# A change to a kernel

A Trainium2 kernel in raw Bass. Each change is traced through the code before it is run; then its result is given, and at the end why.

## The inputs

From the reference program:

~~~python
kernel_name = 'mk_lm_tower_d1_tok_ids256_r4_a9478b'
~~~

The reference program's inputs, by name, type and shape:

~~~text
x: int32 [128, 128]
L0_tok_emb_table: float32 [25001, 64]
L0_tok_geo_table: float32 [25001, 64]
L0_tok_visit_table: float32 [25001, 24]
L0_tok_w_item: float32 [64, 64]
L0_tok_b_item: float32 [64]
L0_tok_w_geo: float32 [64, 64]
L0_tok_b_geo: float32 [64]
L0_tok_w_visit: float32 [24, 64]
L0_tok_b_visit: float32 [64]
L0_tok_w_fuse: float32 [192, 64]
L0_tok_b_fuse: float32 [64]
L0_tok_ln_gamma: float32 [64]
L0_tok_ln_beta: float32 [64]
L0_attn_Wq: float32 [64, 64]
L0_attn_bq: float32 [64]
L0_attn_Wk: float32 [64, 64]
L0_attn_bk: float32 [64]
L0_attn_Wv: float32 [64, 64]
L0_attn_bv: float32 [64]
L0_attn_Wo: float32 [64, 64]
L0_attn_bo: float32 [64]
L0_ffn_attention_mask: float32 [8, 1, 1, 1024]
L0_ffn_wr: float32 [64, 1]
L0_ffn_br: float32 [1]
L0_ffn_w1: float32 [64, 256]
L0_ffn_b1: float32 [256]
L0_ffn_w2: float32 [256, 64]
L0_ffn_b2: float32 [64]
~~~

## The kernel

This version passes the check below. Parts that the changes do not touch are left out, as marked.

~~~python
from contextlib import ExitStack
import concourse.bass as bass
from concourse import mybir
F32 = mybir.dt.float32
F32R = mybir.dt.float32r
BF16 = mybir.dt.bfloat16
I32 = mybir.dt.int32
ALU = mybir.AluOpType
ACT = mybir.ActivationFunctionType
AX = mybir.AxisListType.X
P = 128
D = 64
VD = 24
FEAT = 2 * D + VD
HEADS = 4
HD = D // HEADS
VC = 32
HID = 4 * D
GB = 4
NG = P // GB
GT = GB * P
ROW = P // HEADS
KEEP = P // 2 - 1
LN_EPS = 1e-5
SCALE = HD ** -0.5
LOWEST = -3.0e38
FIRST = 4
TAIL = P - GB * 4
PARTS = ((0, TAIL), (TAIL, P))
DVE_SUMS = ((0, 16), (16, 8), (24, 16), (40, 8), (48, 8), (56, 8), (TAIL, 8), (P - GB, GB))
POOL_SUMS = ((64, 8), (72, 8), (80, 8), (88, 8), (96, 8), (104, 8), (TAIL + 8, 4))
ACT_SCALES = (2, 5)
STORES = "DPDDPDDPPPDPDPD"
SPLIT_ROUNDS = 4
_COLS = [
# ... lines 36 to 45 left out
PACKED = _at
def build(nc, ids, table, packed, out):
    with ExitStack() as ctx:
        def sb(name, shape, dt=F32):
            return ctx.enter_context(nc.sbuf_tensor(name, shape, dt))
        def sem(name):
            return ctx.enter_context(nc.semaphore(name))
# ... lines 53 to 58 left out
        ones = sb("ones", [P, P])
        g_tenth = sb("g_tenth", [P, D])
        b_tenth = sb("b_tenth", [P, D])
        ids_sb = sb("ids_sb", [P, P], I32)
        idx_all = sb("idx_all", [P, P], I32)
        valid = sb("valid", [P, P])
        R = sb("R", [P, P, D])
        Y = sb("Y", [P, P, D])
        W = sb("W", [P, P])
        idx = [sb(f"idx{p}", [P, GB], I32) for p in range(2)]
        G = [sb(f"G{p}", [P, GB, FEAT]) for p in range(2)]
        gv = sb("gv", [P, GB, VD])
        ig_in = sb("ig_in", [P, GT])
        vi_in = sb("vi_in", [P, P])
        cat = sb("cat", [P, GT])
        catv = sb("catv", [P, 2 * P])
        fused = sb("fused", [P, 2 * P])
        st1, st2, st3 = (sb(f"st{n}", [P, GB, 6]) for n in (1, 2, 3))
        mv1, mv2, mv3 = (sb(f"mv{n}", [P, GB, 2]) for n in (1, 2, 3))
        ve1, ve2, ve3 = (sb(f"ve{n}", [P, GB]) for n in (1, 2, 3))
        rs1, rs2, rs3 = (sb(f"rs{n}", [P, GB]) for n in (1, 2, 3))
        rm1 = sb("rm1", [P, GB])
        minus_half = sb("minus_half", [P, GB])
        t1 = sb("t1", [P, GB, D])
        u = sb("u", [P, GB, D])
        u0 = sb("u0", [P, GB, D])
        x2 = sb("x2", [P, GB, D])
        x2t = sb("x2t", [P, 2 * P])
        q_s = [sb(f"q_s{p}", [P, GT]) for p in range(2)]
        k_s = [sb(f"k_s{p}", [P, GT]) for p in range(2)]
        V = [sb(f"V{p}", [P, GB, HEADS, VC]) for p in range(2)]
        neg_max = sb("neg_max", [P, P])
        max_t = sb("max_t", [GB * HEADS, P])
        prob = sb("prob", [P, GB, HEADS, P])
        pv_t = sb("pv_t", [P, GT])
        rsum = sb("rsum", [P, GB, HEADS])
        o = sb("o", [P, GB, P], BF16)
        o_t = sb("o_t", [P, GT], BF16)
        x3 = sb("x3", [P, GB, D])
        x3t = sb("x3t", [P, 2 * P])
        xw = sb("xw", [P, GB, D])
        hid = sb("hid", [P, 2, GT])
        wt_rank = sb("wt_rank", [P, P])
        left = sb("left", [P, P])
        top = sb("top", [P, 8])
        over = sb("over", [P, P])
        equal = sb("equal", [P, P])
        order = sb("order", [P, P])
        room = sb("room", [P, 1])
        coef_t = sb("coef_t", [P, P])
        coef = sb("coef", [P, P])
        psum = ctx.enter_context(nc.psum_tensor("psum", [P, 8, 512], F32))
        bank = [psum[:, n, :] for n in range(8)]
        ids_in = sem("ids_in")
        consts_in = sem("consts_in")
        consts_ready = sem("consts_ready")
        zeros_ready = sem("zeros_ready")
        ids_ready = sem("ids_ready")
        gathered = [sem(f"gathered{p}") for p in range(2)]
        S = {n: sem(n) for n in (
            "idx_ready", "gv_ready", "gt_ready", "vt_ready", "gt_out", "vt_out", "ig_ready",
            "vi_ready",
            "cat_ready", "catv_ready", "fu_ready", "fused_ready", "ft_ready",
            "st1_ready", "mv1_ready", "ve1_ready", "rs1_ready", "rm1_ready", "t1_ready",
            "u0_ready", "u_ready", "h1_ready", "st2_ready", "mv2_ready",
            "ve2_ready", "rs2_ready", "x2_ready",
            "xt_ready", "x2t_ready", "q_ready", "k_ready", "v_ready",
            "qs_ready", "ks_ready", "v_out",
            "s_ready", "max_ready", "mt_ready", "max_t_ready", "max_row_in", "st_ready",
            "prob_ready", "pv_ready", "pvt_out", "pb_ready", "rsum_ready", "o_ready", "ot_ready", "o_t_ready", "wo_ready",
            "h2_ready", "st3_ready", "mv3_ready", "ve3_ready", "rs3_ready", "x3_ready",
            "xw_ready", "w_ready", "r_ready", "x3t_ready", "x3t_out", "f1_ready",
            "hid_ready", "f2_ready", "y_ready",
# ... lines 132 to 139 left out
        def wait(eng, name, per, g, k=None, alone=False):
            k = per if k is None else k
            if type(g) is int:
                if g < 0:
                    return
                if g >= NG:
                    g, k = NG - 1, per
            eng.wait_ge(S[name], g * per + k)
            if alone and type(g) is not int:
                eng.sem_inc(passed, 1)
        def ends(eng, name, per, g, k=None, alone=False):
            if type(g) is int:
                wait(eng, name, per, g, k, alone)
        def on(g):
            return type(g) is not int or 0 <= g < NG
        def of(tile, g):
            return tile[:, bass.ds(g * GB, GB)]
        def pipeline(eng, step, ahead=2):
            turns = (NG - ahead - FIRST) // 2
            for i in range(-2, FIRST):
                step(i, i % 2, i // 2)
            with eng.Fori(0, turns) as t:
                for odd in range(2):
                    step(t * 2 + (FIRST + odd), odd, t + FIRST // 2)
            for i in range(FIRST + 2 * turns, NG + 2):
                step(i, i % 2, i // 2)
        def late(i):
            return type(i) is int and i >= NG
        def ffn_bank(d):
            return 1 if late(d + 1) else 6
        Q_BANKS, K_BANKS = (3, 4), (1, 2)
        def two_banks(banks, part=0):
            first, last = banks
            return psum[:, first:last + 1, part * 2 * P:(part + 1) * 2 * P]
        def by_row(tile):
            return tile.rearrange("p (r n) -> p r n", r=2)
        def slot(s):
            at = s % 2 * 2 + s // 2
            return slice(at * P, (at + 1) * P), at
        def wo_bank(e):
            return bank[3] if late(e + 1) else bank[6]
        block = ctx.enter_context(nc.Block())
        @block.sync
        def _(sp):
            sp.dma_start(ids_sb[:, :], ids).then_inc(ids_in, 16)
            sp.dma_start(wt[:, :], packed).then_inc(consts_in, 16)
            sp.wait_ge(zeros_ready, 3)
            def step(i, odd, half):
                c = i
                if on(c):
                    wait(sp, "max_t_ready", 1, c)
                    sp.dma_start(q_s[odd][HD:P:ROW, :].rearrange("h (b q) -> h b q", b=GB),
                                 max_t[:, :]).then_inc(S["max_row_in"], 16)
            pipeline(sp, step)
            def store(first, count):
                sp.dma_start(out[first:first + count, :, :].rearrange("b t d -> t b d"),
                             R[:, first:first + count, :]).then_inc(stored, 16)
            n_dve = n_pool = 0
            for who in STORES:
                if who == "D":
                    sp.wait_ge(summed, n_dve + 1)
                    store(*DVE_SUMS[n_dve])
                    n_dve += 1
                else:
                    sp.wait_ge(pool_summed, n_pool + 1)
                    store(*POOL_SUMS[n_pool])
                    n_pool += 1
            sp.wait_ge(stored, 16 * len(STORES))
        @block.gpsimd
        def _(pool):
            def fetch(g, par):
                wait(pool, "idx_ready", 1, g, alone=True)
                wait(pool, "gt_ready", 1, g - 2, alone=True)
                wait(pool, "gv_ready", 1, g - 2, alone=True)
                wait(pool, "u_ready", 1, g - 2, alone=True)
                for b in range(GB):
                    pool.indirect_dma_start(
                        G[par][:, b, :], None, table,
                        bass.IndirectOffsetOnAxis(ap=idx[par][:, b:b + 1], axis=0),
                    ).then_inc(gathered[par], 16)
            def rstd(ve, rs, src, dst, g):
                wait(pool, src, 1, g, alone=True)
                pool.tensor_tensor(rs[:, :], ve[:, :], minus_half[:, :], ALU.pow
                                   ).then_inc(S[dst], 1)
            def base(g, par):
                wait(pool, "h1_ready", 1, g - 1, alone=True)
                pool.tensor_tensor(
                    u0[:, :, :], of(valid, g).unsqueeze(2).to_broadcast([P, GB, D]),
                    b_tenth[:, :].unsqueeze(1).to_broadcast([P, GB, D]), ALU.mult
                ).then_inc(S["u0_ready"], 1)
                wait(pool, "u0_ready", 1, g, alone=True)
                pool.tensor_tensor(u[:, :, :], u0[:, :, :], G[par][:, :, 0:D], ALU.add
                                   ).then_inc(S["u_ready"], 1)
            def visit(g, par, g_half):
                pool.wait_ge(gathered[par], g_half * 64 + 64)
                wait(pool, "vt_ready", 1, g - 1, alone=True)
                pool.tensor_copy(gv[:, :, :], G[par][:, :, 2 * D:FEAT]).then_inc(S["gv_ready"], 1)
# ... lines 237 to 250 left out
            def add_routed(n):
                first, count = POOL_SUMS[n]
                part = slice(first, first + count)
                pool.tensor_tensor(Y[:, part, :], Y[:, part, :],
                                   coef[:, part].unsqueeze(2).to_broadcast([P, count, D]),
                                   ALU.mult).then_inc(pool_scaled, 1)
                pool.wait_ge(pool_scaled, n + 1)
                pool.tensor_tensor(R[:, part, :], R[:, part, :], Y[:, part, :], ALU.add
                                   ).then_inc(pool_summed, 1)
            def step(i, odd, half):
                a, d, nxt = i + 2, i - 2, i + 3
                if on(d):
                    rstd(ve3, rs3, "ve3_ready", "rs3_ready", d)
                if on(nxt):
                    fetch(nxt, 1 - odd)
                if on(a):
                    rstd(ve1, rs1, "ve1_ready", "rs1_ready", a)
                if on(d):
                    wait(pool, "x3_ready", 1, d, alone=True)
                    wait(pool, "w_ready", 1, d - 1, alone=True)
                    pool.tensor_tensor(xw[:, :, :], x3[:, :, :],
                                       w["wr"].unsqueeze(1).to_broadcast([P, GB, D]), ALU.mult
                                       ).then_inc(S["xw_ready"], 1)
                    pool.tensor_tensor(of(R, d), of(R, d), x3[:, :, :], ALU.add
                                       ).then_inc(S["r_ready"], 1)
                if on(nxt):
                    visit(nxt, 1 - odd, half + 1 + odd)
                    base(nxt, 1 - odd)
                if on(a):
                    rstd(ve2, rs2, "ve2_ready", "rs2_ready", a)
                if type(i) is int and i >= NG - 1:
                    pool.wait_ge(coef_ready, 1)
                    wait(pool, "y_ready", 1, TAIL // GB - 1)
                    last = len(POOL_SUMS) - 1
                    for n in (range(2, last) if i > NG else (i - NG + 1,)):
                        add_routed(n)
# ... lines 287 to 291 left out
        def _(act):
            def scale_routed(n):
                act.wait_ge(coef_ready, 1)
                wait(act, "y_ready", 1, TAIL // GB - 1)
                first, count = DVE_SUMS[n]
                for q in range(first, first + count):
                    last = act.activation(Y[:, q, :], Y[:, q, :], ACT.Copy, scale=coef[:, q:q + 1])
                last.then_inc(act_scaled, 1)
            act.wait_ge(consts_ready, 1)
            act.wait_ge(zeros_ready, 3)
            def attention_out(e):
                wait(act, "ot_ready", 1, e)
                ends(act, "wo_ready", 1, e - 1)
                act.activation(o_t[:, :], bank[5][:, 0:GT // 2].bitcast(BF16), ACT.Copy
                               ).then_inc(S["o_t_ready"], 1)
            def step(i, odd, half):
                a, b, c, e, d = i + 2, i + 1, i, i - 1, i - 2
                if on(a):
                    wait(act, "gt_ready", 1, a)
                    act.activation(ig_in[:, :], bank[4][:, :], ACT.Copy).then_inc(S["gt_out"], 1)
                    wait(act, "vt_ready", 1, a)
                    act.activation(vi_in[0:GB * VD, :], bank[5][0:GB * VD, 0:P], ACT.Copy
                                   ).then_inc(S["vt_out"], 1)
                    wait(act, "ig_ready", 1, a)
# ... lines 316 to 320 left out
                if on(e):
                    wait(act, "pv_ready", 1, e)
                    act.activation(pv_t[:, :], bank[5][:, :], ACT.Copy
                                   ).then_inc(S["pvt_out"], 1)
                if on(a):
                    wait(act, "fu_ready", 1, a)
                    ends(act, "ft_ready", 1, a - 1)
                    act.activation(fused[:, :], bank[6][:, 0:2 * P], ACT.Gelu, bias=w["b_fu"]
                                   ).then_inc(S["fused_ready"], 1)
                if on(b):
                    wait(act, "xt_ready", 1, b)
                    ends(act, "v_ready", 1, b - 1)
                    act.activation(x2t[:, :], bank[4][:, 0:2 * P], ACT.Copy).then_inc(S["x2t_ready"], 1)
                if on(c):
                    wait(act, "mt_ready", 1, c)
                    ends(act, "max_row_in", 16, c - 1)
                    act.activation(max_t[:, :], bank[0][0:GB * HEADS, 0:P], ACT.Copy
                                   ).then_inc(S["max_t_ready"], 1)
                if on(b):
                    wait(act, "q_ready", 2, b)
                    ends(act, "st_ready", HEADS, b - 2)
                    act.activation(by_row(q_s[1 - odd][:, :]), two_banks(Q_BANKS),
                                   ACT.Identity, bias=w["b_q"]).then_inc(S["qs_ready"], 1)
                if late(i):
                    scale_routed(ACT_SCALES[i - NG])
                if on(d):
                    wait(act, "x3t_ready", 1, d)
                    act.activation(x3t[:, :], bank[ffn_bank(d) + 1][:, 0:2 * P], ACT.Copy
                                   ).then_inc(S["x3t_out"], 1)
                if on(e) and late(i):
                    attention_out(e)
                if on(d):
                    ends(act, "f2_ready", 1, d - 1)
                    for m in range(2):
                        wait(act, "f1_ready", 4, d)
                        act.activation(by_row(hid[:, m, :]), two_banks((ffn_bank(d), ffn_bank(d) + 1), m),
                                       ACT.Gelu_apprx_tanh, bias=w["b_1"][:, m:m + 1]
                                       ).then_inc(S["hid_ready"], 1)
                for h in range(HEADS):
                    if on(c):
                        ends(act, "pv_ready", 1, c - 1)
                        wait(act, "st_ready", HEADS, c, h + 1)
                        act.activation(prob[:, :, h, :],
                                       bank[h].rearrange("p (b q) -> p b q", b=GB),
                                       ACT.Exp, scale=SCALE).then_inc(S["prob_ready"], 1)
                    if h == 0 and on(e) and not late(i):
                        attention_out(e)
            pipeline(act, step)
        @block.vector
        def _(dve):
            dve.wait_ge(ids_in, 16)
            dve.tensor_scalar(idx_all[:, :], ids_sb[:, :], 0, 25000, ALU.max, ALU.min
                              ).then_inc(ids_ready, 1)
            dve.tensor_scalar(valid[:, :], ids_sb[:, :], 0, None, ALU.not_equal
                              ).then_inc(ids_ready, 1)
            dve.wait_ge(ids_ready, 2)
            dve.tensor_copy(idx[0][:, :], of(idx_all, 0)).then_inc(S["idx_ready"], 1)
            dve.memset(ones[:, :], 1.0)
            dve.wait_ge(consts_in, 16)
            dve.tensor_copy(wo_part[:, 0, :], w["w_o"])
            dve.tensor_copy(ident_bf[:, :], ident)
            dve.tensor_scalar(g_tenth[:, :], w["gamma"], 0.1, None, ALU.mult)
            dve.tensor_scalar(b_tenth[:, :], w["beta"], 0.1, None, ALU.mult
                              ).then_inc(vector_step, 1)
            dve.wait_ge(vector_step, 1)
            dve.tensor_tensor(wo_rest[:, 0, :], w["w_o"], wo_part[:, 0, :], ALU.subtract
                              ).then_inc(vector_step, 1)
            dve.wait_ge(vector_step, 2)
            dve.tensor_copy(wo_part[:, 1, :], wo_rest[:, 0, :]).then_inc(vector_step, 1)
            dve.wait_ge(vector_step, 3)
            dve.tensor_tensor(wo_rest[:, 1, :], wo_rest[:, 0, :], wo_part[:, 1, :], ALU.subtract
                              ).then_inc(vector_step, 1)
            dve.wait_ge(vector_step, 4)
# ... lines 394 to 396 left out
            dve.wait_ge(zeros_ready, 3)
            def stats(src, st, done, g):
                for b in range(GB):
                    last = dve.bn_stats(st[:, b, :], src(b))
                last.then_inc(S[done], 1)
            def moments(st, mv, ve, st_done, mv_done, ve_done, g):
                wait(dve, st_done, 1, g, alone=True)
                for b in range(GB):
                    last = dve.bn_aggr(mv[:, b, :], st[:, b, :])
                last.then_inc(S[mv_done], 1)
                wait(dve, mv_done, 1, g)
                dve.tensor_scalar(ve[:, :], mv[:, :, 1], LN_EPS, None, ALU.add
                                  ).then_inc(S[ve_done], 1)
            def normalize(dst, src, mv, rs, done, g):
                for b in range(GB):
                    last = dve.tensor_scalar(dst[:, b, :], src(b), mv[:, b, 0:1], rs[:, b:b + 1],
                                             ALU.subtract, ALU.mult)
                last.then_inc(S[done], 1)
            def kept(g):
                return lambda s: R[:, bass.ds(g * GB + s, 1), :].rearrange("p b d -> p (b d)")
            ft = bank[5][:, 0:GB * D].rearrange("p (b d) -> p b d", b=GB)
            n = [setup_steps]
            def done(ins):
                n[0] += 1
                ins.then_inc(vector_step, 1)
                dve.wait_ge(vector_step, n[0])
            def take_weights(part):
                rows = slice(0, PARTS[part][1] - PARTS[part][0])
                dve.wait_ge(wT_ready, part + 1)
                done(dve.tensor_scalar(wt_rank[rows, :], bank[4 * (1 - part)][rows, 0:P],
                                       w["br"][rows, :], None, ALU.add))
            def rounds(part, r0, r1):
                rows = slice(0, PARTS[part][1] - PARTS[part][0])
                for r in range(r0, r1):
                    src = left if r else wt_rank
                    done(dve.max(top[rows, :], src[rows, :]))
                    done(dve.match_replace(left[rows, :], top[rows, :], src[rows, :], LOWEST))
            def select(part):
                rows = slice(0, PARTS[part][1] - PARTS[part][0])
                done(dve.max(top[rows, :], left[rows, :]))
                least = top[rows, KEEP % 8 - 1:KEEP % 8]
                dve.tensor_scalar(over[rows, :], wt_rank[rows, :], least, None, ALU.is_gt)
                done(dve.tensor_scalar(equal[rows, :], wt_rank[rows, :], least, None,
                                       ALU.is_equal))
                dve.tensor_reduce(room[rows, :], over[rows, :], AX, ALU.add, negate=True)
# ... lines 442 to 449 left out
            def take_coef(part):
                dve.wait_ge(cT_ready, part + 1)
                first, end = PARTS[part]
                dve.tensor_copy(coef[:, first:end], bank[4][:, 0:end - first]
                                ).then_inc(coef_ready, 1)
                dve.wait_ge(coef_ready, part + 1)
            def add_routed(n):
                first, count = DVE_SUMS[n]
                part = slice(first, first + count)
                if n in ACT_SCALES:
                    dve.wait_ge(act_scaled, ACT_SCALES.index(n) + 1)
                else:
                    dve.tensor_tensor(Y[:, part, :], Y[:, part, :],
                                      coef[:, part].unsqueeze(2).to_broadcast([P, count, D]),
                                      ALU.mult).then_inc(scaled, 1)
                    dve.wait_ge(scaled, n + 1 - sum(m < n for m in ACT_SCALES))
                dve.tensor_tensor(R[:, part, :], R[:, part, :], Y[:, part, :], ALU.add
                                  ).then_inc(summed, 1)
            def ffn_out(d):
                wait(dve, "f2_ready", 1, d)
                dve.tensor_tensor(
                    of(Y, d), bank[ffn_bank(d) + 1][:, 0:GB * D].rearrange("p (b d) -> p b d", b=GB),
                    w["b2"].unsqueeze(1).to_broadcast([P, GB, D]), ALU.add
                ).then_inc(S["y_ready"], 1)
            def maxima(c, heads):
                for h in heads:
                    wait(dve, "s_ready", HEADS, c, h + 1)
                    dve.tensor_reduce(neg_max[:, GB * h:GB * h + GB],
                                      bank[h].rearrange("p (b k) -> p b k", b=GB),
                                      AX, ALU.max, negate=True).then_inc(S["max_ready"], 1)
            def step(i, odd, half):
                a, b, c, e, d = i + 2, i + 1, i, i - 1, i - 2
                if on(i + 3):
                    dve.tensor_copy(idx[1 - odd][:, :], of(idx_all, i + 3)
                                    ).then_inc(S["idx_ready"], 1)
                if on(d):
                    wait(dve, "wo_ready", 1, d)
                    dve.tensor_tensor(of(R, d), of(R, d),
                                      wo_bank(d)[:, 0:GB * D].rearrange("p (b d) -> p b d", b=GB),
                                      ALU.add).then_inc(S["h2_ready"], 1)
                if on(b):
                    moments(st2, mv2, ve2, "st2_ready", "mv2_ready", "ve2_ready", b)
                if on(d):
                    wait(dve, "h2_ready", 1, d, alone=True)
                    stats(kept(d), st3, "st3_ready", d)
                if on(c):
                    maxima(c, (0,))
                if on(d):
                    moments(st3, mv3, ve3, "st3_ready", "mv3_ready", "ve3_ready", d)
                if on(c):
                    maxima(c, (1,))
                if type(i) is int and i == NG - 2:
                    take_weights(0)
                if on(b):
                    wait(dve, "rs2_ready", 1, b)
                    ends(dve, "xt_ready", 1, b - 1)
                    normalize(x2, kept(b), mv2, rs2, "x2_ready", b)
                if on(c):
                    maxima(c, (2, 3))
                if late(i):
                    add_routed(1 if i == NG else 4)
                if on(d):
                    wait(dve, "rs3_ready", 1, d)
                    ends(dve, "r_ready", 1, d - 1)
                    ends(dve, "x3t_ready", 1, d - 1)
                    normalize(x3, kept(d), mv3, rs3, "x3_ready", d)
                if on(e):
                    pv = bank[5][:, :].rearrange("p (b h d) -> p b h d", b=GB, h=HEADS)
                    wait(dve, "pb_ready", 1, e)
                    dve.reciprocal(rsum[:, :, :], pv[:, :, :, HD]).then_inc(S["rsum_ready"], 1)
                    wait(dve, "rsum_ready", 1, e)
                    ends(dve, "ot_ready", 1, e - 1)
                    dve.tensor_tensor(
                        o[:, :, 0:D].rearrange("p b (h d) -> p b h d", h=HEADS), pv[:, :, :, 0:HD],
                        rsum[:, :, :].unsqueeze(3).to_broadcast([P, GB, HEADS, HD]), ALU.mult
                    ).then_inc(S["o_ready"], 1)
                if on(b):
                    wait(dve, "k_ready", 2, b)
                    ends(dve, "st_ready", HEADS, b - 2)
                    dve.tensor_scalar(by_row(k_s[1 - odd][:, :]), two_banks(K_BANKS), w["b_k"],
                                      None, ALU.add).then_inc(S["ks_ready"], 1)
                if on(a):
                    wait(dve, "ft_ready", 1, a, alone=True)
                    stats(lambda s: ft[:, s, :], st1, "st1_ready", a)
                if on(a):
                    moments(st1, mv1, ve1, "st1_ready", "mv1_ready", "ve1_ready", a)
                    for s in range(GB):
                        last = dve.scalar_tensor_tensor(t1[:, s, :], ft[:, s, :], mv1[:, s, 0:1],
                                                        g_tenth[:, :], ALU.subtract, ALU.mult)
                    last.then_inc(S["t1_ready"], 1)
                if on(b):
                    wait(dve, "v_ready", 1, b)
                    ends(dve, "pv_ready", 1, b - 2)
                    dve.tensor_tensor(
                        V[1 - odd][:, :, :, 0:HD],
                        bank[4][:, 0:GB * D].rearrange("p (b h d) -> p b h d", b=GB, h=HEADS),
                        w["bv"].rearrange("p (h d) -> p h d", h=HEADS).unsqueeze(1).to_broadcast(
                            [P, GB, HEADS, HD]), ALU.add).then_inc(S["v_out"], 1)
                if on(a):
                    wait(dve, "t1_ready", 1, a, alone=True)
                    ends(dve, "u_ready", 1, a)
                    wait(dve, "rs1_ready", 1, a, alone=True)
                    dve.tensor_tensor(rm1[:, :], rs1[:, :], of(valid, a), ALU.mult
                                      ).then_inc(S["rm1_ready"], 1)
                    wait(dve, "rm1_ready", 1, a, alone=True)
                    for s in range(GB):
                        last = dve.scalar_tensor_tensor(kept(a)(s), t1[:, s, :], rm1[:, s:s + 1],
                                                        u[:, s, :], ALU.mult, ALU.add)
                    last.then_inc(S["h1_ready"], 1)
                if on(a):
                    wait(dve, "h1_ready", 1, a, alone=True)
                    stats(kept(a), st2, "st2_ready", a)
                if on(d):
                    wait(dve, "xw_ready", 1, d)
                    dve.tensor_reduce(of(W, d), xw[:, :, :], AX, ALU.add
                                      ).then_inc(S["w_ready"], 1)
                if type(i) is int and i == NG - 2:
                    rounds(0, 0, SPLIT_ROUNDS)
                if type(i) is int and i == NG - 1:
                    rounds(0, SPLIT_ROUNDS, KEEP // 8)
                    select(0)
                if type(i) is int and i == NG - 1:
                    take_coef(0)
                    wait(dve, "r_ready", 1, TAIL // GB - 1)
                    add_routed(0)
                if on(d) and not late(i):
                    ffn_out(d)
                if type(i) is int and i == NG:
                    add_routed(2)
                    add_routed(3)
# ... lines 580 to 588 left out
            ffn_out(NG - 1)
            wait(dve, "y_ready", 1, NG - 1)
            add_routed(7)
        @block.tensor
        def _(pe):
            pe.wait_ge(consts_ready, 1)
            pe.wait_ge(zeros_ready, 3)
            mm = nc.tensor.matmul
            def attention_t(e):
                ends(pe, "o_ready", 1, e)
                wait(pe, "t1_ready", 1, e + 3)
                for s in range(GB):
                    last = mm(bank[5][:, s * P // 2:(s + 1) * P // 2].bitcast(BF16),
                              o[:, s, :], ident_bf[:, :], start=True, stop=True,
                              is_transpose=True)
                last.then_inc(S["ot_ready"], 1)
            def project(e):
                wait(pe, "o_t_ready", 1, e)
                if late(e + 1):
                    ends(pe, "prob_ready", GB, e)
                else:
                    ends(pe, "hid_ready", 2, e - 1)
                for s in range(GB):
                    for n in range(3):
                        last = mm(wo_bank(e)[:, s * D:(s + 1) * D],
                                  o_t[0:D + 1, s * P:(s + 1) * P], wo_part[0:D + 1, n, :],
                                  start=(n == 0), stop=(n == 2))
                last.then_inc(S["wo_ready"], 1)
            def ffn_second(d):
                wait(pe, "hid_ready", 2, d)
                for s in range(GB):
                    for m in range(2):
                        last = mm(bank[ffn_bank(d) + 1][:, s * D:(s + 1) * D],
                                  hid[:, m, slot(s)[0]], w["w_2"][:, m * D:(m + 1) * D],
                                  start=(m == 0), stop=(m == 1))
                last.then_inc(S["f2_ready"], 1)
            def weights_t(part):
                first, end = PARTS[part]
                wait(pe, "w_ready", 1, end // GB - 1)
                wait(pe, "v_out", 1, NG - 2 + part)
                mm(bank[4 * (1 - part)][0:end - first, 0:P], W[:, first:end], ident,
                   start=True, stop=True, is_transpose=True).then_inc(wT_ready, 1)
            def coefficients(part):
                rows = slice(0, PARTS[part][1] - PARTS[part][0])
                pe.wait_ge(coefT_ready, part + 1)
                mm(bank[4][:, rows], coef_t[rows, :], ident[rows, rows],
                   start=True, stop=True, is_transpose=True).then_inc(cT_ready, 1)
            def values(odd):
                for s in range(GB):
                    for h in range(HEADS):
                        last = mm(bank[5][h * VC:(h + 1) * VC, s * P:(s + 1) * P],
                                  V[1 - odd][:, s, h, :], prob[:, slot(s)[1], h, :],
                                  start=True, stop=True, tile_position=(0, h * VC))
                last.then_inc(S["pv_ready"], 1)
            def values_back(e):
                wait(pe, "pvt_out", 1, e)
                for s in range(GB):
                    last = mm(bank[5][:, s * P:(s + 1) * P], pv_t[:, s * P:(s + 1) * P], ident,
                              start=True, stop=True, is_transpose=True)
                last.then_inc(S["pb_ready"], 1)
            def scores_t(odd, at):
                tok = slice(at * P, (at + 1) * P)
                for h in range(HEADS):
                    rows = slice(ROW * h, ROW * h + ROW)
                    last = mm(bank[h][:, tok], k_s[odd][rows, tok], q_s[odd][rows, tok],
                              start=True, stop=True, tile_position=(ROW * h, 0))
                    if at == GB - 1:
                        last.then_inc(S["st_ready"], 1)
            def step(i, odd, half):
                a, b, c, e, d = i + 2, i + 1, i, i - 1, i - 2
                if type(i) is int and i == NG - 2:
                    weights_t(0)
                if type(i) is int and i == NG + 1:
                    weights_t(1)
                if on(a):
                    pe.wait_ge(gathered[odd], (half + 1) * 64 + 64)
                    wait(pe, "v_out", 1, a - 2)
                    for s in range(GB):
                        last = mm(bank[4][:, s * P:(s + 1) * P], G[odd][:, s, 0:2 * D], ident,
                                  start=True, stop=True, is_transpose=True)
                    last.then_inc(S["gt_ready"], 1)
                if on(a):
                    wait(pe, "gv_ready", 1, a)
                    ends(pe, "t1_ready", 1, a - 1)
                    wait(pe, "o_t_ready", 1, a - 4)
                    mm(bank[5][0:GB * VD, 0:P], gv[:, :, :].rearrange("p b d -> p (b d)"), ident,
                       start=True, stop=True, is_transpose=True).then_inc(S["vt_ready"], 1)
                if on(c):
                    wait(pe, "ks_ready", 1, c)
                    wait(pe, "qs_ready", 1, c)
                    wait(pe, "prob_ready", HEADS, c - 1)
                    for at in range(GB):
                        tok = slice(at * P, (at + 1) * P)
                        for h in range(HEADS):
                            rows = slice(ROW * h, ROW * h + ROW)
                            last = mm(bank[h][:, tok], q_s[odd][rows, tok], k_s[odd][rows, tok],
                                      start=True, stop=True, tile_position=(ROW * h, 0))
                            if at == GB - 1:
                                last.then_inc(S["s_ready"], 1)
                if on(a):
                    wait(pe, "gt_out", 1, a)
                    wait(pe, "h2_ready", 1, a - 4)
                    mm(bank[6][:, :], w["w_ig"], ig_in[:, :], start=True, stop=True
                       ).then_inc(S["ig_ready"], 1)
                if on(a):
                    wait(pe, "vt_out", 1, a)
                    ends(pe, "y_ready", 1, a - 5)
                    for n in range(2):
                        last = mm(bank[7][:, n * P:(n + 1) * P],
                                  w["w_vi"][0:GB * VD, n * P:(n + 1) * P], vi_in[0:GB * VD, :],
                                  start=True, stop=True)
# ... lines 700 to 713 left out
                if on(b):
                    wait(pe, "x2_ready", 1, b)
                    ends(pe, "gt_out", 1, b + 1)
                    for j in range(2):
# ... lines 718 to 723 left out
                if on(c):
                    wait(pe, "max_ready", GB, c)
                    mm(bank[0][:, 0:P], neg_max[:, :], ident, start=True, stop=True,
                       is_transpose=True).then_inc(S["mt_ready"], 1)
                if on(b):
                    wait(pe, "x2t_ready", 1, b)
                    ends(pe, "max_ready", GB, b - 1)
                    for r in range(2):
                        rows = slice(r * D, r * D + D)
                        mm(bank[Q_BANKS[r]][:, 0:2 * P], w["w_q"][rows, :], x2t[rows, :],
                           start=True, stop=True, tile_position=(r * D, 0)
                           ).then_inc(S["q_ready"], 1)
                    for r in range(2):
                        rows = slice(r * D, r * D + D)
                        mm(bank[K_BANKS[r]][:, 0:2 * P], w["w_k"][rows, :], x2t[rows, :],
                           start=True, stop=True, tile_position=(r * D, 0)
                           ).then_inc(S["k_ready"], 1)
                if on(d):
                    wait(pe, "x3_ready", 1, d)
                    ends(pe, "catv_ready", 1, d + 4)
                    for j in range(2):
                        last = mm(bank[ffn_bank(d) + 1][:, j * P:(j + 1) * P],
                                  x3[:, 2 * j:2 * j + 2, :].rearrange("p r d -> p (r d)"),
                                  ident, start=True, stop=True, is_transpose=True)
                    last.then_inc(S["x3t_ready"], 1)
                if on(e) and late(i):
                    attention_t(e)
                    project(e)
                if type(i) is int and i == NG + 1:
                    ffn_second(NG - 2)
                if on(a):
                    wait(pe, "fused_ready", 1, a)
                    wait(pe, "o_ready", 1, a - 3)
                    for n in range(2):
                        last = mm(bank[5][:, n * P:(n + 1) * P], fused[:, n * P:(n + 1) * P],
                                  ident, start=True, stop=True, is_transpose=True)
                    last.then_inc(S["ft_ready"], 1)
                if on(d):
                    wait(pe, "x3t_out", 1, d)
                    ends(pe, "fused_ready", 1, d + 4)
                    for m in range(2):
                        for r in range(2):
                            rows = slice(r * D, r * D + D)
                            mm(bank[ffn_bank(d) + r][:, m * 2 * P:(m + 1) * 2 * P],
                               w["w_1"][rows, m * P:(m + 1) * P], x3t[rows, :],
                               start=True, stop=True, tile_position=(r * D, 0)
                               ).then_inc(S["f1_ready"], 1)
                if on(b):
                    wait(pe, "qs_ready", 1, b)
                    for j in range(2):
                        last = mm(bank[4][:, j * P:(j + 1) * P], x2t[:, j * P:(j + 1) * P],
                                  w["w_v"], start=True, stop=True)
                    last.then_inc(S["v_ready"], 1)
                if on(c):
                    wait(pe, "max_row_in", 16, c)
                    wait(pe, "qs_ready", 1, c + 1)
                    wait(pe, "ks_ready", 1, c + 1)
                    for at in range(GB):
                        if at == GB - 1 and type(c) is int and c == NG - 1:
                            coefficients(0)
                        scores_t(odd, at)
                if on(e) and not late(i):
                    attention_t(e)
                if on(d) and not late(i):
                    ffn_second(d)
                if on(e) and not late(i):
                    project(e)
            pipeline(pe, step)
            coefficients(1)
            ffn_second(NG - 1)
def kernel(x, L0_tok_emb_table, L0_tok_geo_table, L0_tok_visit_table, L0_tok_w_item,
           L0_tok_b_item, L0_tok_w_geo, L0_tok_b_geo, L0_tok_w_visit, L0_tok_b_visit,
# ... lines 796 to 803 left out
    def per_head(wt):
        wide = np.zeros((wt.shape[0], HEADS, ROW), np.float32)
        wide[:, :, :HD] = wt.reshape(wt.shape[0], HEADS, HD)
        return wide.reshape(wt.shape[0], P)
    for n, src in (("w_q", L0_attn_Wq), ("w_k", L0_attn_Wk)):
        c[n][:D] = c[n][D:] = per_head(np.asarray(src).T)
    c["w_v"][:D, :D] = c["w_v"][D:, D:] = np.asarray(L0_attn_Wv).T
    c["w_1"][:D] = c["w_1"][D:] = np.asarray(L0_ffn_w1)
# ... lines 812 to 822 left out
    for n, src in (("gamma", L0_tok_ln_gamma), ("beta", L0_tok_ln_beta), ("bv", L0_attn_bv),
                   ("b2", L0_ffn_b2), ("wr", L0_ffn_wr), ("br", L0_ffn_br)):
        c[n][:] = np.asarray(src).reshape(1, -1)
    c["b_ig"][:D, 0], c["b_ig"][D:, 0] = np.asarray(L0_tok_b_item), np.asarray(L0_tok_b_geo)
    for n, src in (("b_vi", L0_tok_b_visit), ("b_fu", L0_tok_b_fuse)):
        c[n][:D, 0] = c[n][D:, 0] = np.asarray(src)
    for n, src in (("b_q", L0_attn_bq), ("b_k", L0_attn_bk)):
# ... lines 830 to 839 left out
    args = [nc.dram_tensor(n, a.shape, mybir.dt.from_np(a.dtype), kind="ExternalInput").ap()
            for n, a in arrays.items()]
    out = nc.dram_tensor("out", (P, P, D), F32, kind="ExternalOutput").ap()
# ... lines 843 to 846 left out
~~~

## The check

Each version is built for the chip and then run in the instruction-level simulator with its race detector on. The run must end, and the outputs must be finite and agree with the reference within bounds. A version can fail by a data race, a semaphore race, a deadlock, NaN or inf, wrong values, a read of memory that it has not written, or a refusal by the build. The simulator fills memory that was never written with NaN and refuses most reads of bytes that still belong to an earlier tile.

## Change 1, to the kernel above

~~~diff
--- before.py
+++ after.py
@@ -79,9 +79,12 @@
         rs1, rs2, rs3 = (sb(f"rs{n}", [P, GB]) for n in (1, 2, 3))
         rm1 = sb("rm1", [P, GB])
         minus_half = sb("minus_half", [P, GB])
+        c1 = sb("c1", [P, GB, D])
         t1 = sb("t1", [P, GB, D])
+        s1 = sb("s1", [P, GB, D])
         u = sb("u", [P, GB, D])
         u0 = sb("u0", [P, GB, D])
+        c2 = sb("c2", [P, GB, D])
         x2 = sb("x2", [P, GB, D])
         x2t = sb("x2t", [P, 2 * P])
         q_s = [sb(f"q_s{p}", [P, GT]) for p in range(2)]
@@ -94,10 +97,12 @@
         rsum = sb("rsum", [P, GB, HEADS])
         o = sb("o", [P, GB, P], BF16)
         o_t = sb("o_t", [P, GT], BF16)
+        c3 = sb("c3", [P, GB, D])
         x3 = sb("x3", [P, GB, D])
         x3t = sb("x3t", [P, 2 * P])
         xw = sb("xw", [P, GB, D])
         hid = sb("hid", [P, 2, GT])
+        loaded = sb("loaded", [1, 1])
         wt_rank = sb("wt_rank", [P, P])
         left = sb("left", [P, P])
         top = sb("top", [P, 8])
@@ -119,7 +124,7 @@
             "idx_ready", "gv_ready", "gt_ready", "vt_ready", "gt_out", "vt_out", "ig_ready",
             "vi_ready",
             "cat_ready", "catv_ready", "fu_ready", "fused_ready", "ft_ready",
-            "st1_ready", "mv1_ready", "ve1_ready", "rs1_ready", "rm1_ready", "t1_ready",
+            "st1_ready", "mv1_ready", "ve1_ready", "rs1_ready", "rm1_ready", "c1_ready", "t1_ready", "s1_ready", "c2_ready", "c3_ready",
             "u0_ready", "u_ready", "h1_ready", "st2_ready", "mv2_ready",
             "ve2_ready", "rs2_ready", "x2_ready",
             "xt_ready", "x2t_ready", "q_ready", "k_ready", "v_ready",
@@ -299,11 +304,6 @@
                 last.then_inc(act_scaled, 1)
             act.wait_ge(consts_ready, 1)
             act.wait_ge(zeros_ready, 3)
-            def attention_out(e):
-                wait(act, "ot_ready", 1, e)
-                ends(act, "wo_ready", 1, e - 1)
-                act.activation(o_t[:, :], bank[5][:, 0:GT // 2].bitcast(BF16), ACT.Copy
-                               ).then_inc(S["o_t_ready"], 1)
             def step(i, odd, half):
                 a, b, c, e, d = i + 2, i + 1, i, i - 1, i - 2
                 if on(a):
@@ -344,11 +344,10 @@
                 if late(i):
                     scale_routed(ACT_SCALES[i - NG])
                 if on(d):
+                    act.activation(loaded[:, :], w["b_q"][0:1, :], ACT.Gelu_apprx_tanh)
                     wait(act, "x3t_ready", 1, d)
                     act.activation(x3t[:, :], bank[ffn_bank(d) + 1][:, 0:2 * P], ACT.Copy
                                    ).then_inc(S["x3t_out"], 1)
-                if on(e) and late(i):
-                    attention_out(e)
                 if on(d):
                     ends(act, "f2_ready", 1, d - 1)
                     for m in range(2):
@@ -363,8 +362,6 @@
                         act.activation(prob[:, :, h, :],
                                        bank[h].rearrange("p (b q) -> p b q", b=GB),
                                        ACT.Exp, scale=SCALE).then_inc(S["prob_ready"], 1)
-                    if h == 0 and on(e) and not late(i):
-                        attention_out(e)
             pipeline(act, step)
         @block.vector
         def _(dve):
@@ -407,11 +404,14 @@
                 wait(dve, mv_done, 1, g)
                 dve.tensor_scalar(ve[:, :], mv[:, :, 1], LN_EPS, None, ALU.add
                                   ).then_inc(S[ve_done], 1)
-            def normalize(dst, src, mv, rs, done, g):
-                for b in range(GB):
-                    last = dve.tensor_scalar(dst[:, b, :], src(b), mv[:, b, 0:1], rs[:, b:b + 1],
-                                             ALU.subtract, ALU.mult)
-                last.then_inc(S[done], 1)
+            def over_features(column):
+                return column.unsqueeze(2).to_broadcast([P, GB, D])
+            def center(dst, src, mv, done):
+                dve.tensor_tensor(dst[:, :, :], src, over_features(mv[:, :, 0]), ALU.subtract
+                                  ).then_inc(S[done], 1)
+            def scale(dst, src, rs, done):
+                dve.tensor_tensor(dst[:, :, :], src[:, :, :], over_features(rs[:, :]), ALU.mult
+                                  ).then_inc(S[done], 1)
             def kept(g):
                 return lambda s: R[:, bass.ds(g * GB + s, 1), :].rearrange("p b d -> p (b d)")
             ft = bank[5][:, 0:GB * D].rearrange("p (b d) -> p b d", b=GB)
@@ -489,6 +489,7 @@
                                       ALU.add).then_inc(S["h2_ready"], 1)
                 if on(b):
                     moments(st2, mv2, ve2, "st2_ready", "mv2_ready", "ve2_ready", b)
+                    center(c2, of(R, b), mv2, "c2_ready")
                 if on(d):
                     wait(dve, "h2_ready", 1, d, alone=True)
                     stats(kept(d), st3, "st3_ready", d)
@@ -496,6 +497,7 @@
                     maxima(c, (0,))
                 if on(d):
                     moments(st3, mv3, ve3, "st3_ready", "mv3_ready", "ve3_ready", d)
+                    center(c3, of(R, d), mv3, "c3_ready")
                 if on(c):
                     maxima(c, (1,))
                 if type(i) is int and i == NG - 2:
@@ -503,7 +505,8 @@
                 if on(b):
                     wait(dve, "rs2_ready", 1, b)
                     ends(dve, "xt_ready", 1, b - 1)
-                    normalize(x2, kept(b), mv2, rs2, "x2_ready", b)
+                    wait(dve, "c2_ready", 1, b)
+                    scale(x2, c2, rs2, "x2_ready")
                 if on(c):
                     maxima(c, (2, 3))
                 if late(i):
@@ -512,7 +515,8 @@
                     wait(dve, "rs3_ready", 1, d)
                     ends(dve, "r_ready", 1, d - 1)
                     ends(dve, "x3t_ready", 1, d - 1)
-                    normalize(x3, kept(d), mv3, rs3, "x3_ready", d)
+                    wait(dve, "c3_ready", 1, d)
+                    scale(x3, c3, rs3, "x3_ready")
                 if on(e):
                     pv = bank[5][:, :].rearrange("p (b h d) -> p b h d", b=GB, h=HEADS)
                     wait(dve, "pb_ready", 1, e)
@@ -531,12 +535,17 @@
                 if on(a):
                     wait(dve, "ft_ready", 1, a, alone=True)
                     stats(lambda s: ft[:, s, :], st1, "st1_ready", a)
+                if on(e):
+                    wait(dve, "ot_ready", 1, e)
+                    dve.tensor_copy(o_t[:, :], bank[4][:, 2 * P:4 * P].bitcast(BF16)
+                                    ).then_inc(S["o_t_ready"], 1)
                 if on(a):
                     moments(st1, mv1, ve1, "st1_ready", "mv1_ready", "ve1_ready", a)
-                    for s in range(GB):
-                        last = dve.scalar_tensor_tensor(t1[:, s, :], ft[:, s, :], mv1[:, s, 0:1],
-                                                        g_tenth[:, :], ALU.subtract, ALU.mult)
-                    last.then_inc(S["t1_ready"], 1)
+                    center(c1, ft, mv1, "c1_ready")
+                    wait(dve, "c1_ready", 1, a)
+                    dve.tensor_tensor(t1[:, :, :], c1[:, :, :],
+                                      g_tenth[:, :].unsqueeze(1).to_broadcast([P, GB, D]), ALU.mult
+                                      ).then_inc(S["t1_ready"], 1)
                 if on(b):
                     wait(dve, "v_ready", 1, b)
                     ends(dve, "pv_ready", 1, b - 2)
@@ -552,10 +561,10 @@
                     dve.tensor_tensor(rm1[:, :], rs1[:, :], of(valid, a), ALU.mult
                                       ).then_inc(S["rm1_ready"], 1)
                     wait(dve, "rm1_ready", 1, a, alone=True)
-                    for s in range(GB):
-                        last = dve.scalar_tensor_tensor(kept(a)(s), t1[:, s, :], rm1[:, s:s + 1],
-                                                        u[:, s, :], ALU.mult, ALU.add)
-                    last.then_inc(S["h1_ready"], 1)
+                    scale(s1, t1, rm1, "s1_ready")
+                    wait(dve, "s1_ready", 1, a)
+                    dve.tensor_tensor(of(R, a), s1[:, :, :], u[:, :, :], ALU.add
+                                      ).then_inc(S["h1_ready"], 1)
                 if on(a):
                     wait(dve, "h1_ready", 1, a, alone=True)
                     stats(kept(a), st2, "st2_ready", a)
@@ -595,10 +604,10 @@
             pe.wait_ge(zeros_ready, 3)
             mm = nc.tensor.matmul
             def attention_t(e):
-                ends(pe, "o_ready", 1, e)
-                wait(pe, "t1_ready", 1, e + 3)
+                wait(pe, "o_ready", 1, e)
+                ends(pe, "gt_out", 1, e + 3)
                 for s in range(GB):
-                    last = mm(bank[5][:, s * P // 2:(s + 1) * P // 2].bitcast(BF16),
+                    last = mm(bank[4][:, 2 * P + s * D:2 * P + (s + 1) * D].bitcast(BF16),
                               o[:, s, :], ident_bf[:, :], start=True, stop=True,
                               is_transpose=True)
                 last.then_inc(S["ot_ready"], 1)
@@ -669,8 +678,7 @@
                     last.then_inc(S["gt_ready"], 1)
                 if on(a):
                     wait(pe, "gv_ready", 1, a)
-                    ends(pe, "t1_ready", 1, a - 1)
-                    wait(pe, "o_t_ready", 1, a - 4)
+                    ends(pe, "c1_ready", 1, a - 1)
                     mm(bank[5][0:GB * VD, 0:P], gv[:, :, :].rearrange("p b d -> p (b d)"), ident,
                        start=True, stop=True, is_transpose=True).then_inc(S["vt_ready"], 1)
                 if on(c):
@@ -746,8 +754,9 @@
                                   x3[:, 2 * j:2 * j + 2, :].rearrange("p r d -> p (r d)"),
                                   ident, start=True, stop=True, is_transpose=True)
                     last.then_inc(S["x3t_ready"], 1)
+                if on(e):
+                    attention_t(e)
                 if on(e) and late(i):
-                    attention_t(e)
                     project(e)
                 if type(i) is int and i == NG + 1:
                     ffn_second(NG - 2)
@@ -782,8 +791,6 @@
                         if at == GB - 1 and type(c) is int and c == NG - 1:
                             coefficients(0)
                         scores_t(odd, at)
-                if on(e) and not late(i):
-                    attention_t(e)
                 if on(d) and not late(i):
                     ffn_second(d)
                 if on(e) and not late(i):
~~~

### Trace

1. The hunks, in order.
   - SBUF: new `c1`, `s1`, `c2`, `c3`, each [P, GB, D] F32 (1 KiB per partition), and `loaded` [1, 1].
   - Semaphores: five new names, `c1_ready`, `s1_ready`, `c2_ready`, `c3_ready`.. in fact four, since `t1_ready` already existed.
   - ScalarE: `attention_out` and both its calls go; a Gelu activation into `loaded` is added before the `x3t` copy.
   - VectorE: `normalize` becomes `center` and `scale`, for x2 and x3; t1 now uses `center` and the R update `scale`.
   - VectorE: a new copy reads `bank[4][:, 2 * P:4 * P]` into `o_t` and increments `o_t_ready`.
   - TensorE: `attention_t` writes bank 4, columns 256 to 511, waits on `o_ready` and `gt_out`, and moves to just after the x3 transposes.
   - TensorE: the bank 5 visit transpose waits on `c1_ready` and drops `o_t_ready`.

2. Space and semaphores. Growth is about 4 KiB against R and Y at 32 KiB each, plus smaller tiles. Part of the total is unprinted, but the printed part is far below the limit. Four semaphores do not approach 256 on the printed names.

3. Shapes. `2 * P + s * D` for s=3 ends at 512, the end of the bank. 64 fp32 columns bitcast to 128 bf16, matching `o[:, s, :]`. The copy reads 256 fp32 = 512 bf16, matching `o_t` [P, GT]. A narrow VectorE read of PSUM is legal, and the destination is SBUF. `over_features(mv[:, :, 0])` gives [P, GB, D]. `c1` takes one PSUM input (`ft`) and one SBUF input. These operands fit.

4. Is each new same-engine read behind a wait? `moments` waits `mv_done`, then `center` reads mv. `c2_ready`, `c3_ready`, `c1_ready` and `s1_ready` are each waited on before the dependent instruction. `scale(x2...)` also follows `rs2_ready`, and the R update follows `ends(dve, "u_ready", 1, a)` and `rs1_ready`. `c2` reads R(b), complete since `h1_ready` in the previous step. GpSimd adds x3 to R(d) only after `x3_ready`, which follows the c3 read. No gap here.

5. Is `o_t` overwritten under `project(e-1)`? The wait `ends(act, "wo_ready", 1, e - 1)` is gone. VectorE at the same step executes `wait(dve, "wo_ready", 1, d)` with d = e-1 before the copy. At i=1, d=-1 and nothing has been read; at i=10, wo_ready for group 8 precedes the write for group 9; at i=32, group 30 precedes 31. Covered.

6. Can bank 5 be overwritten too early without the `o_t_ready` wait? Bank 5 no longer holds the attention transpose. The visit transpose of a follows `wait(pe, "v_out", 1, a - 2)`; that v_out belongs to the previous VectorE step and comes after `c1` there, so `ft` has been read. The ft transposes wait `o_ready` for a-3 = e, so pb has been read.

7. Deadlock? At i=10, TensorE's `attention_t(9)` waits o_ready(9). VectorE produces it before its waits on k_ready, ft_ready and ot_ready, needing pb_ready(9) (the lines issuing `values` are left out; the unchanged ft wait on o_ready requires it too). TensorE then issues ft, VectorE passes ft_ready(12), takes ot_ready(9) and writes o_t; `project(9)` comes last. At i=32, `project(31)` follows attention_t, and VectorE reaches the copy after wo_ready(30) and pb_ready(31). No cycle appears.

8. The `loaded` activation reads `w["b_q"]`, filled before `consts_ready`, and nobody reads `loaded`. Its writes repeat on one engine, and between two of them ScalarE waits for `f1_ready`, which TensorE raises after waiting for ScalarE's later `x3t_out`. It does not affect values.

9. Bank 4 users within a step, by TensorE order at i=10 (a=12, b=11, e=9):
   - gt transposes of 12, all columns, after v_out(10);
   - x2 transposes of 11 (write partly left out), read by ScalarE as `bank[4][:, 0:2 * P]` into x2t;
   - q of 11: `Q_BANKS, K_BANKS = (3, 4), (1, 2)`, so r=1 writes `bank[4][:, 0:2 * P]`, after x2t_ready(11);
   - attention_t(9), columns 256 to 511;
   - v of 11, columns 0 to 255, after qs_ready(11).

10. Does attention_t(9) wait for ScalarE's read of q? ScalarE runs `act.activation(by_row(q_s[1 - odd][:, :]), two_banks(Q_BANKS), ...)` after q_ready, reading bank 4 and incrementing qs_ready(11). Between the q matmuls and attention_t, TensorE waits x3_ready(8) and o_ready(9). Those come from VectorE, whose printed waits up to `o` are wo_ready(8), st2/mv2, rs2, s_ready, rs3 and pb_ready(9); none carries qs_ready(11). `ends(pe, "gt_out", 1, e + 3)` is an earlier ScalarE increment and is empty in the loop. The first wait on qs_ready(11) is before v, after attention_t.
    So TensorE may write bank 4 columns 256 to 511 while ScalarE reads columns 0 to 255, across all 128 partitions. The bytes are disjoint, but the Trainium skill's PSUM page says two engines in one bank and quadrant at once collide even at disjoint columns.

11. Does v wait for VectorE's read of the attention transpose? The copy waits ot_ready(9) and sits after `stats` on ft(12). TensorE, after ft, waits x3t_out(8) and qs_ready(11) before writing v into bank 4. Neither comes from VectorE's copy; o_t_ready(9) is first waited on in `project(9)`, later. VectorE issues the copy after ft_ready(12), just when TensorE moves through f1 to v, so a second unordered pair exists in the same bank.

12. Could the detector's ordering be at byte level only? By bytes, both pairs are disjoint and all overlapping uses are ordered: gt(13) waits v_out(11), after the copy in VectorE order; attention_t follows x2t and gt_out. The stated check names a PSUM bank conflict as a race. The kernel before the change kept such halves apart: ScalarE's hid read of half m=0 waits for all four f1_ready increments, and `attention_t` shared bank 5 only behind t1_ready, with o_t_ready ahead of the next write.

13. End of the loop. coefficients(0) puts at most 112 columns in bank 4 at i=31; attention_t(31) at i=32 waits o_ready(31), issued by VectorE after `take_coef(0)`. coefficients(1) follows `project`, which waited on o_t_ready. These are ordered.

14. Weighing. Data flow, shapes and progress hold. The exposed places are both in bank 4: attention_t against ScalarE's q read, and v against VectorE's o_t copy. Neither pair has an ordering semaphore, and both recur from early steps. The forecast is a data race reported as a PSUM bank conflict; the remaining doubt is whether the detector compares banks or only bytes.

Verdict before the run: it fails with a data race (chance of passing: 39 in 100).

### Result

The version failed with a data race.

~~~text
PsumBankConflict: PSUM bank conflict (core 0): Activation READ(psum) and the earlier PE WRITE(psum) both use PSUM bank 4, partitions 0-31, and nothing orders them: the earlier instruction is PE instruction #146 and engine Activation is only synchronized with PE instructions through #140.
Prior Instruction I-2384 :  PE Matmult out=[dt.bfloat16@psum_set+4992:[[8192, 128], [1, 128]]] in=[dt.bfloat16@ident_bf_set:[[128, 128], [1, 128]], dt.bfloat16@o_set+384:[[512, 128], [1, 128]]] start_tensor_calc=True stop_tensor_calc=True is_transpose=True tile_size=(128, 128) tile_position=(0, 0)  update:S[ot_ready]++1
Current Instruction I-641 : ACT Activation wait:S[st_ready]>=4 out=[dt.float32@q_s0_set:[[512, 128], [1, 512]]] in=[dt.float32@psum_set+1536:[[4096, 128], [512, 2], [1, 256]], dt.float32@wt_set+2052:[[2056, 128], [1, 1]], 1, 0] func=ActivationFunctionType.Identity  update:S[qs_ready]++1
~~~

## Trying a fix

Step 10 found this: PE #146, reading `o_set+384`, is `attention_t(0)`'s last transpose; I-641 reads q of group 2 from bank 4 (`S[st_ready]>=4`). The transposes must wait for `qs_ready`, and step 11's twin, v against the `o_t` copy, for `o_t_ready`; waits keep the new layout.

~~~diff
--- before.py
+++ after.py
@@ -607,4 +607,5 @@
                 wait(pe, "o_ready", 1, e)
                 ends(pe, "gt_out", 1, e + 3)
+                wait(pe, "qs_ready", 1, e + 2)
                 for s in range(GB):
                     last = mm(bank[4][:, 2 * P + s * D:2 * P + (s + 1) * D].bitcast(BF16),
@@ -780,4 +781,5 @@
                 if on(b):
                     wait(pe, "qs_ready", 1, b)
+                    wait(pe, "o_t_ready", 1, e)
                     for j in range(2):
                         last = mm(bank[4][:, j * P:(j + 1) * P], x2t[:, j * P:(j + 1) * P],
~~~

Group `e + 2` is `b`, so ScalarE's q read ends before the transposes, and VectorE's copy ends before v. Both waits are fed by work TensorE issued earlier: q and mt for the first, the transposes and ft for the second, so no cycle appears. Past the last group `wait` clamps the count; before the first it returns. The remaining risk is an unordered pair in left-out lines or a fault later in the run. Chance of passing: 85 in 100.

The patched version passed the check.

The run confirms that with both waits the check ends without a report; the patched version was not run on a chip. The patch cures the fault and keeps the bank 4 layout. The transposes now follow ScalarE's q read, and v follows VectorE's `o_t` copy. Neither wait was tested alone, so the run does not prove that the second pair would have been reported.

## Why change 1 failed

The deciding rule is by bank and 32-partition quadrant, as the message and the Trainium skill's PSUM page both have it: disjoint columns do not separate two engines. Before the change, these transposes went to bank 5 behind `t1_ready`, so no attention transpose met the q read in bank 4. On a chip the page reports `PSUM_COLLISION` and mostly wrong reads when such accesses overlap, so harm is possible there (not run).

The trace in hindsight. Step 10 decided it, naming the exact pair at i = 10; the message shows it at i = 1, where the peeled `gt_out` wait is active and still does not order it. One sentence of step 12 is false: "The stated check names a PSUM bank conflict as a race." The stated check names data races and does not mention a PSUM bank conflict; that name comes from the message. Step 1's first count of five new semaphore names is corrected to four in the same line. Step 12's doubt about bytes or banks is settled: the detector compares banks. Step 11's second pair, v matmuls against the `o_t` copy in bank 4, was not run to a report; the patched version orders it by `o_t_ready`. Step 14 leaves out a third pair in bank 4, ScalarE's q read against VectorE's `o_t` copy (two reads collide as well); the first new wait orders it through `ot_ready`. Step 10's list of VectorE's printed waits is incomplete: it omits some on VectorE's own increments, such as `h2_ready`, `c2_ready` and `rsum_ready`, but none of them carries `qs_ready`. Steps 2, 7 and 9 touched left-out lines, but the finding does not depend on them.

To carry over. When a result moves into unused columns of a PSUM bank, list every other engine's access to that bank in the same 32-partition quadrants around the new write and its read, and find the waits that order each pair, because disjoint columns do not separate them.
